# A change to a kernel

A Trainium2 kernel in Tile. Each change is traced through the code before it is run; then its result is given, and at the end why.

## The inputs

From the reference program:

~~~python
kernel_name = 'mk_hybrid_d2_jaxref_r8_9e3780'
~~~

The reference program's inputs, by name, type and shape:

~~~text
L0_attn_a_x: float32 [4, 256, 256]
L0_attn_a_Wk: float32 [256, 256]
L0_attn_a_bk: float32 [256]
L0_attn_a_Wv: float32 [256, 256]
L0_attn_a_bv: float32 [256]
L0_attn_a_Wr: float32 [256, 256]
L0_attn_a_br: float32 [256]
L0_attn_a_Wo: float32 [256, 256]
L0_attn_a_bo: float32 [256]
L0_attn_a_tmk: float32 [256]
L0_attn_a_tmv: float32 [256]
L0_attn_a_tmr: float32 [256]
L0_attn_a_u: float32 [256]
L0_attn_a_w: float32 [256]
L0_attn_b_in_proj_w: float32 [1160, 256]
L0_attn_b_conv_w: float32 [640, 4]
L0_attn_b_conv_b: float32 [640]
L0_attn_b_dt_bias: float32 [8]
L0_attn_b_A_log: float32 [8]
L0_attn_b_D: float32 [8]
L0_attn_b_norm_w: float32 [512]
L0_attn_b_out_proj_w: float32 [256, 512]
L0_ffn_wg: float32 [256, 8]
L0_ffn_W: float32 [8, 256, 256]
L0_ffn_b: float32 [8, 256]
L1_attn_a_Wq: float32 [256, 256]
L1_attn_a_Wk: float32 [256, 64]
L1_attn_a_Wv: float32 [256, 64]
L1_attn_a_Wo: float32 [256, 256]
L1_attn_a_bo: float32 [256]
L1_attn_b_Wq: float32 [256, 256]
L1_attn_b_Wkv: float32 [256, 128]
L1_attn_b_Wo: float32 [256, 256]
L1_attn_b_bo: float32 [256]
L1_ffn_router_w: float32 [32, 256]
L1_ffn_gate_w: float32 [32, 96, 256]
L1_ffn_up_w: float32 [32, 96, 256]
L1_ffn_down_w: float32 [32, 256, 96]
~~~

## The kernel

This version passes the check below.

~~~python
from contextlib import ExitStack
import concourse.bass as bass
import concourse.tile as tile
from concourse import mybir
from concourse.masks import make_identity
from concourse._compat import with_exitstack
F32 = mybir.dt.float32
I32 = mybir.dt.int32
U32 = mybir.dt.uint32
AF = mybir.ActivationFunctionType
ALU = mybir.AluOpType
AX = mybir.AxisListType
PSUM = bass.MemoryType.PSUM
P = 128
D = 256
NC = D // P
NG = 2
TG = 512
S = 256
NT = TG // P
E0 = 8
E1 = 32
I1 = 96
TOPK = 4
NH, HP, NS = 8, 64, 64
DI = NH * HP
AH, AG, AD = 16, 4, 16
NEG = -1e30
@with_exitstack
def two_blocks(ctx: ExitStack, tc: tile.TileContext, a: dict, out: bass.AP):
    nc = tc.nc
    const = ctx.enter_context(tc.tile_pool(name="const", bufs=1))
    small = ctx.enter_context(tc.tile_pool(name="small", bufs=3))
    com = ctx.enter_context(tc.tile_pool(name="com", bufs=2))
    ps = ctx.enter_context(tc.tile_pool(name="ps", bufs=5, space=PSUM))
    psa = ctx.enter_context(tc.tile_pool(name="psa", bufs=3, space=PSUM))
    def mm_tile(name, parts=P):
        return ps.tile([P, 512], F32, tag="mm", name=name)[:parts]
    def acc_tile(name):
        return psa.tile([P, 512], F32, tag="acc", name=name)
    def load(name, shape, pool, eng=None):
        t = pool.tile(shape, F32, tag=name, name=f"{name}_sb")
        (eng or nc.sync).dma_start(t, a[name])
        return t
    x = []
    xin = a["x"].rearrange("(g t p) d -> g p t d", g=NG, p=P)
    xout = out.rearrange("(g t p) d -> g p t d", g=NG, p=P)
    for g in range(NG):
        xg = const.tile([P, NT, D], F32, tag=f"x{g}", name=f"x{g}")
        for t in range(NT):
            nc.sync.dma_start(xg[:, t, :], xin[g, :, t, :])
        x.append(xg)
    ident = const.tile([P, P], F32, tag="ident", name="ident")
    make_identity(nc, ident)
    neghalf = const.tile([P, NT], F32, tag="neghalf", name="neghalf")
    nc.gpsimd.memset(neghalf, -0.5)
    vec = load("vec", [P, NC, 8], const, nc.scalar)
    row = const.tile([P, 3 * D + 3 * NH], F32, tag="row", name="row")
    nc.scalar.dma_start(row, a["row"].partition_broadcast(P))
    bo0, bo1a, bo1b = (row[:, i * D:(i + 1) * D] for i in range(3))
    dtb, alog, dres = (row[:, 3 * D + i * NH:3 * D + (i + 1) * NH] for i in range(3))
    def rsqrt(dst, src, n):
        nc.gpsimd.tensor_tensor(dst, src, neghalf[:, :n], ALU.pow)
    def layernorm_T(g, name, dst):
        xg = x[g]
        st = small.tile([P, NT, 6], F32, tag="bnst", name=f"st_{name}")
        mv = small.tile([P, NT, 2], F32, tag="bnmv", name=f"mv_{name}")
        for t in range(NT):
            nc.vector.bn_stats(st[:, t, :], xg[:, t, :])
            nc.vector.bn_aggr(mv[:, t, :], st[:, t, :])
        var = small.tile([P, NT], F32, tag="var", name=f"var_{name}")
        nc.vector.tensor_scalar(var, mv[:, :, 1], 1e-5, None, ALU.add)
        rstd = small.tile([P, NT], F32, tag="rstd", name=f"rstd_{name}")
        rsqrt(rstd, var, NT)
        xn = com.tile([P, NT, D], F32, tag="xn", name=f"xn_{name}")
        for t in range(NT):
            nc.vector.tensor_scalar(
                xn[:, t, :], xg[:, t, :], mv[:, t, 0:1], rstd[:, t:t + 1],
                ALU.subtract, ALU.mult)
        for c in range(NC):
            pt = mm_tile(f"pt_{name}_{c}")
            for t in range(NT):
                nc.tensor.transpose(
                    pt[:, t * P:(t + 1) * P], xn[:, t, c * P:(c + 1) * P], ident)
            d = dst(c)
            nc.scalar.copy(d, pt.rearrange("p (b s) -> p b s", b=2) if len(d.shape) == 3 else pt)
    def normed(g, name):
        xnT = com.tile([P, NC, TG], F32, tag="xnT", name=f"xnT_{name}")
        layernorm_T(g, name, lambda c: xnT[:, c, :])
        return xnT
    def project(dst, w, rhs, n=NC):
        for c in range(n):
            nc.tensor.matmul(dst, w(c), rhs(c), start=(c == 0), stop=(c == n - 1))
    def add_row(g, r):
        nc.gpsimd.tensor_tensor(
            x[g], x[g], r.unsqueeze(1).to_broadcast([P, NT, D]), ALU.add)
    def project_out(g, t, name, lhs, w, n):
        po = mm_tile(f"po_{name}_{t}")
        project(po[:, :D], lhs, w, n)
        nc.vector.tensor_tensor(x[g][:, t, :], po[:, :D], x[g][:, t, :], ALU.add)
    def l0_attn_a(pool, wpool):
        wk, wv, wr, wo = (
            load(n, [P, NC, D], wpool, nc.scalar if i % 2 else nc.sync)
            for i, n in enumerate(("L0a_Wk", "L0a_Wv", "L0a_Wr", "L0a_Wo")))
        tm = vec[:, :, 0:3]
        bk, bv, br, u, w = (vec[:, :, i] for i in range(3, 8))
        omt = const.tile([P, NC, 3], F32, tag="omt", name="omt")
        nc.vector.tensor_scalar(omt, tm, -1.0, 1.0, ALU.mult, ALU.add)
        bku = const.tile([P, NC], F32, tag="bku", name="bku")
        nc.vector.tensor_tensor(bku, bk, u, ALU.add)
        bkuw = const.tile([P, NC], F32, tag="bkuw", name="bkuw")
        nc.vector.tensor_tensor(bkuw, bku, w, ALU.subtract)
        negw = const.tile([P, NC], F32, tag="negw", name="negw")
        nc.vector.tensor_scalar(negw, w, -1.0, None, ALU.mult)
        mixed = []
        for g in range(NG):
            xp = pool.tile([P, NC, 2, S + 1], F32, tag="xp", name=f"xp_{g}")
            nc.gpsimd.memset(xp[:, :, :, 0:1], 0.0)
            layernorm_T(g, f"a0_{g}", lambda c: xp[:, c, :, 1:S + 1])
            add_row(g, bo0)
            mix = []
            for j in range(3):
                m = pool.tile([P, NC, 2, S], F32, tag=f"mix{j}", name=f"mix{j}_{g}")
                for c in range(NC):
                    tmp = pool.tile([P, 2, S], F32, tag="mixtmp", name=f"mixtmp_{g}_{j}_{c}")
                    nc.scalar.activation(
                        tmp, xp[:, c, :, 0:S], AF.Copy, scale=omt[:, c, j:j + 1])
                    nc.vector.scalar_tensor_tensor(
                        m[:, c], xp[:, c, :, 1:S + 1], tm[:, c, j:j + 1], tmp,
                        ALU.mult, ALU.add)
                m = m.rearrange("p c b s -> p c (b s)")
                if j == 2:
                    nc.scalar.activation(m, m, AF.Silu)
                mix.append(m)
            mixed.append(mix)
        for g in range(NG):
            mk, mv_, mr = mixed[g]
            yT = pool.tile([P, NC, TG], F32, tag="yT", name=f"yT_{g}")
            for e in range(NC):
                es = slice(e * P, (e + 1) * P)
                def new(n):
                    return pool.tile([P, 2, S], F32, tag=n, name=f"{n}_{g}_{e}")
                def flat(t):
                    return t.rearrange("p b s -> p (b s)")
                pk = mm_tile(f"pk_{g}_{e}")
                project(pk, lambda c: wk[:, c, es], lambda c: mk[:, c, :])
                top, low = new("top"), new("low")
                nc.vector.tensor_scalar(
                    flat(top), pk, bku[:, e:e + 1], w[:, e:e + 1], ALU.add, ALU.max)
                nc.vector.tensor_scalar(
                    flat(low), pk, bkuw[:, e:e + 1], 0.0, ALU.add, ALU.min)
                nc.scalar.activation(top, top, AF.Exp, bias=negw[:, e:e + 1], scale=-1.0)
                nc.scalar.activation(low, low, AF.Exp)
                pv = mm_tile(f"pv_{g}_{e}")
                project(pv, lambda c: wv[:, c, es], lambda c: mv_[:, c, :])
                ev = new("ev")
                nc.vector.scalar_tensor_tensor(
                    flat(ev), pv, bv[:, e:e + 1], flat(low), ALU.add, ALU.mult)
                sa, sb = new("sa"), new("sb")
                for b in range(2):
                    nc.vector.tensor_tensor_scan(
                        sa[:, b, :], top[:, b, :], ev[:, b, :], 0.0, ALU.mult, ALU.add)
                    nc.vector.tensor_tensor_scan(
                        sb[:, b, :], top[:, b, :], low[:, b, :], 0.0, ALU.mult, ALU.add)
                rb = new("rb")
                nc.vector.reciprocal(flat(rb), flat(sb))
                nc.gpsimd.tensor_tensor(sa, sa, rb, ALU.mult)
                pr = mm_tile(f"pr_{g}_{e}")
                project(pr, lambda c: wr[:, c, es], lambda c: mr[:, c, :])
                nc.vector.scalar_tensor_tensor(
                    yT[:, e, :], pr, br[:, e:e + 1], flat(sa), ALU.add, ALU.mult)
            for t in range(NT):
                project_out(g, t, f"a0_{g}", lambda c: yT[:, c, t * P:(t + 1) * P],
                            lambda c: wo[:, c, :], NC)
    def l0_ffn(name, wg, W, b, desc):
        for g in range(NG):
            xnT = normed(g, f"{name}_{g}")
            pl = mm_tile(f"pl_{name}_{g}")[:, :NT * E0].rearrange("p (t e) -> p t e", e=E0)
            for t in range(NT):
                project(pl[:, t, :], lambda c: xnT[:, c, t * P:(t + 1) * P],
                        lambda c: wg[:, c, :])
            def new(n, w=E0):
                return small.tile([P, NT, w], F32, tag=f"f0{n}", name=f"{n}_{name}_{g}")
            mx = new("mx", 1)
            nc.vector.tensor_reduce(mx, pl, AX.X, ALU.max)
            ls = new("ls")
            nc.vector.tensor_tensor(ls, pl, mx.to_broadcast([P, NT, E0]), ALU.subtract)
            ex = new("ex")
            nc.scalar.activation(ex, ls, AF.Exp)
            sm = new("sm", 1)
            nc.vector.tensor_reduce(sm, ex, AX.X, ALU.add)
            pm = new("pm", 1)
            nc.vector.tensor_reduce(pm, ex, AX.X, ALU.max)
            nc.vector.reciprocal(sm, sm)
            nc.vector.tensor_tensor(pm, pm, sm, ALU.mult)
            key = new("key")
            nc.vector.scalar_tensor_tensor(
                key, ls, 0.0, desc.unsqueeze(1).to_broadcast([P, NT, E0]),
                ALU.is_ge, ALU.mult)
            km = new("km", 1)
            nc.vector.tensor_reduce(km, key, AX.X, ALU.max)
            comb = new("comb")
            nc.vector.tensor_tensor(comb, key, km.to_broadcast([P, NT, E0]), ALU.is_equal)
            nc.vector.tensor_tensor(comb, comb, pm.to_broadcast([P, NT, E0]), ALU.mult)
            pc = mm_tile(f"pc_{name}_{g}", E0)
            for t in range(NT):
                nc.tensor.transpose(pc[:, t * P:(t + 1) * P], comb[:, t, :], ident)
            cT = small.tile([E0, TG], F32, tag="f0cT", name=f"cT_{name}_{g}")
            nc.scalar.copy(cT, pc)
            for t in range(NT):
                for pr in range(E0 // 2):
                    pe = mm_tile(f"pe_{name}_{g}_{t}_{pr}")
                    project(pe, lambda c: xnT[:, c, t * P:(t + 1) * P],
                            lambda c: W[:, c, pr * 512:(pr + 1) * 512])
                    for h in range(2):
                        e = 2 * pr + h
                        nc.vector.scalar_tensor_tensor(
                            x[g][:, t, :], pe[:, h * D:(h + 1) * D], comb[:, t, e:e + 1],
                            x[g][:, t, :], ALU.mult, ALU.add)
                project_out(g, t, f"{name}_{g}", lambda c: cT[:, t * P:(t + 1) * P],
                            lambda c: b, 1)
    def l0_attn_b(pool, win, wout, cw, nw, m384, strict, ones):
        negA = const.tile([P, NH], F32, tag="negA", name="negA")
        nc.scalar.activation(negA, alog, AF.Exp)
        nc.vector.tensor_scalar(negA, negA, -1.0, None, ALU.mult)
        tiles = [(DI + j * P, P) for j in range(4)] + [(2 * DI, NS), (2 * DI + NS, NS)]
        keep = []
        for g in range(NG):
            xnT = normed(g, f"b0_{g}")
            hT = []
            for j, (col, m) in enumerate(tiles):
                pcv = mm_tile(f"pcv_{g}_{j}", m)
                project(pcv, lambda c: win[:, c, col:col + m], lambda c: xnT[:, c, :])
                pcv = pcv.rearrange("p (b s) -> p b s", b=2)
                cv = pool.tile([P, 2, S], F32, tag=f"cv{j}", name=f"cv{j}_{g}")[:m]
                nc.scalar.activation(
                    cv, pcv, AF.Identity, scale=cw[:m, j, 3:4], bias=cw[:m, j, 4:5])
                for k in range(3):
                    sh = 3 - k
                    nc.vector.scalar_tensor_tensor(
                        cv[:, :, sh:], pcv[:, :, :S - sh], cw[:m, j, k:k + 1],
                        cv[:, :, sh:], ALU.mult, ALU.add)
                nc.scalar.activation(cv, cv, AF.Silu)
                hT.append(cv.rearrange("p b s -> p (b s)"))
            pd = mm_tile(f"pd_{g}")[:, :NT * NH].rearrange("p (t h) -> p t h", h=NH)
            sg = pool.tile([P, NT, DI], F32, tag="sg", name=f"sg_{g}")
            for t in range(NT):
                project(pd[:, t, :], lambda c: xnT[:, c, t * P:(t + 1) * P],
                        lambda c: win[:, c, 2 * DI + 2 * NS:])
            v = small.tile([P, NT, NH], F32, tag="dtv", name=f"dtv_{g}")
            nc.vector.tensor_tensor(
                v, pd, dtb.unsqueeze(1).to_broadcast([P, NT, NH]), ALU.add)
            for t in range(NT):
                pg = mm_tile(f"pg_{g}_{t}")
                project(pg, lambda c: xnT[:, c, t * P:(t + 1) * P], lambda c: win[:, c, :DI])
                nc.scalar.activation(sg[:, t, :], pg, AF.Silu)
            keep.append((hT, v, sg))
        steps = []
        for g in range(NG):
            v = keep[g][1]
            def new(n):
                return small.tile([P, NT, NH], F32, tag=f"dt{n}", name=f"dt{n}_{g}")
            z, w1, ln, eq, dt, ad = (new(n) for n in ("z", "w1", "ln", "eq", "dt", "ad"))
            nc.scalar.activation(z, v, AF.Abs)
            nc.scalar.activation(z, z, AF.Exp, scale=-1.0)
            nc.vector.tensor_scalar(w1, z, 1.0, None, ALU.add)
            nc.scalar.activation(ln, w1, AF.Ln)
            nc.vector.tensor_scalar(eq, w1, 1.0, None, ALU.is_equal)
            nc.vector.tensor_tensor(ln, ln, eq, ALU.add)
            nc.vector.scalar_tensor_tensor(w1, w1, -1.0, eq, ALU.add, ALU.add)
            nc.vector.reciprocal(w1, w1)
            nc.vector.tensor_tensor(ln, ln, w1, ALU.mult)
            nc.vector.tensor_tensor(ln, ln, z, ALU.mult)
            nc.vector.scalar_tensor_tensor(dt, v, 0.0, ln, ALU.max, ALU.add)
            nc.vector.tensor_tensor(
                ad, dt, negA.unsqueeze(1).to_broadcast([P, NT, NH]), ALU.mult)
            steps.append((dt, ad))
        for g in range(NG):
            hT, _, sg = keep[g]
            dt, ad = steps[g]
            hdt = pool.tile([P, NT, NH, HP], F32, tag="hdt", name=f"hdt_{g}")
            hd = pool.tile([P, NT, NH, HP], F32, tag="hd", name=f"hd_{g}")
            for t in range(NT):
                ph = mm_tile(f"ph_{g}_{t}")
                for j in range(4):
                    nc.tensor.transpose(
                        ph[:, j * P:(j + 1) * P], hT[j][:, t * P:(t + 1) * P], ident)
                ph = ph.rearrange("p (h q) -> p h q", h=NH)
                nc.vector.tensor_tensor(
                    hdt[:, t], ph, dt[:, t, :].unsqueeze(2).to_broadcast([P, NH, HP]), ALU.mult)
                nc.vector.tensor_tensor(
                    hd[:, t], ph, dres.unsqueeze(2).to_broadcast([P, NH, HP]), ALU.mult)
            for b in range(2):
                s0, s1 = b * S, b * S + P
                BT, CT = hT[4], hT[5]
                pG = mm_tile(f"pG_{g}_{b}")
                nc.tensor.matmul(pG[:, :S], BT[:, s0:s0 + P], CT[:, s0:s0 + S],
                                 start=True, stop=True)
                nc.tensor.matmul(pG[:, S:S + P], BT[:, s1:s1 + P], CT[:, s1:s1 + P],
                                 start=True, stop=True)
                Gm = pool.tile([P, S + P], F32, tag="Gm", name=f"Gm_{g}_{b}")
                nc.vector.tensor_tensor(Gm, pG[:, :S + P], m384, ALU.mult)
                pY = [acc_tile(f"pY{i}_{g}_{b}") for i in range(2)]
                def apply(h, L):
                    hs = slice(h * HP, (h + 1) * HP)
                    nc.tensor.matmul(pY[0][:, hs], L[:, :P], hdt[:, 2 * b, h, :],
                                     start=True, stop=True)
                    nc.tensor.matmul(pY[1][:, hs], L[:, P:S], hdt[:, 2 * b, h, :],
                                     start=True, stop=False)
                    nc.tensor.matmul(pY[1][:, hs], L[:, S:], hdt[:, 2 * b + 1, h, :],
                                     start=False, stop=True)
                behind = []
                for h in range(NH):
                    n = f"{g}_{b}_{h}"
                    au = pool.tile([P, S + P], F32, tag="au", name=f"au_{n}", bufs=4)
                    nc.gpsimd.tensor_scalar(
                        au[:, :S], m384[:, :S], ad[:, 2 * b, h:h + 1], None, ALU.mult)
                    nc.gpsimd.tensor_scalar(
                        au[:, S:], m384[:, S:], ad[:, 2 * b + 1, h:h + 1], None, ALU.mult)
                    pS = mm_tile(f"pS_{n}")
                    nc.tensor.matmul(pS[:, :S], strict, au[:, :S], start=True, stop=False)
                    nc.tensor.matmul(pS[:, P:S], ones, au[:, S:], start=False, stop=True)
                    nc.tensor.matmul(pS[:, S:S + P], strict, au[:, S:], start=True, stop=True)
                    L = pool.tile([P, S + P], F32, tag="L", name=f"L_{n}", bufs=4)
                    nc.scalar.activation(L, pS[:, :S + P], AF.Exp)
                    nc.vector.tensor_tensor(L, L, Gm, ALU.mult)
                    behind.append((h, L))
                    if len(behind) > 2:
                        apply(*behind.pop(0))
                for h, L in behind:
                    apply(h, L)
                ss = small.tile([P, 2], F32, tag="ss", name=f"ss_{g}_{b}")
                yf = pool.tile([P, 2, DI], F32, tag="yf", name=f"yf_{g}_{b}")
                for i in range(2):
                    t = 2 * b + i
                    nc.vector.tensor_tensor(
                        yf[:, i, :], pY[i], hd[:, t].rearrange("p h q -> p (h q)"), ALU.add)
                    nc.gpsimd.tensor_tensor(yf[:, i, :], yf[:, i, :], sg[:, t, :], ALU.mult)
                    sq = pool.tile([P, DI], F32, tag="sq", name=f"sq_{g}_{b}_{i}")
                    nc.scalar.activation(
                        sq, yf[:, i, :], AF.Square, accum_out=ss[:, i:i + 1])
                rs = small.tile([P, 2], F32, tag="rs", name=f"rs_{g}_{b}")
                nc.vector.tensor_scalar(ss, ss, 1.0 / DI, 1e-6, ALU.mult, ALU.add)
                rsqrt(rs, ss, 2)
                yfT = pool.tile([P, 4, S], F32, tag="yfT", name=f"yfT_{g}_{b}")
                for cc in range(2):
                    pt = mm_tile(f"pyt_{g}_{b}_{cc}")
                    for k in range(2):
                        c = 2 * cc + k
                        for i in range(2):
                            nc.tensor.transpose(
                                pt[:, k * S + i * P:k * S + (i + 1) * P],
                                yf[:, i, c * P:(c + 1) * P], ident)
                    for k in range(2):
                        c = 2 * cc + k
                        nc.scalar.activation(
                            yfT[:, c, :], pt[:, k * S:(k + 1) * S], AF.Copy,
                            scale=nw[:, c:c + 1])
                for i in range(2):
                    t = 2 * b + i
                    po = mm_tile(f"pob_{g}_{t}")
                    project(po[:, :D], lambda c: yfT[:, c, i * P:(i + 1) * P],
                            lambda c: wout[:, c, :], 4)
                    nc.vector.scalar_tensor_tensor(
                        x[g][:, t, :], po[:, :D], rs[:, i:i + 1], x[g][:, t, :],
                        ALU.mult, ALU.add)
    def l1_attn(name, pool, wq, wk, wv, wo, bo, head, biased):
        for g in range(NG):
            xnT = normed(g, f"{name}_{g}")
            add_row(g, bo)
            qT = pool.tile([P, AG, TG], F32, tag="qT", name=f"qT_{name}_{g}")
            for c in range(AH // AG):
                pq = mm_tile(f"pq_{name}_{g}_{c}")
                project(pq, lambda k: wq[:, k, c, :], lambda k: xnT[:, k, :])
                nc.scalar.activation(qT[:, c, :], pq, AF.Copy, scale=AD ** -0.5)
            pk = mm_tile(f"pk_{name}_{g}")
            project(pk, lambda k: wk[:, k, :], lambda k: xnT[:, k, :])
            kT = pool.tile([P, TG], F32, tag="kT", name=f"kT_{name}_{g}")
            nc.vector.tensor_copy(kT, pk)
            pv = mm_tile(f"pv_{name}_{g}")
            for t in range(NT):
                project(pv[:, t * 64:(t + 1) * 64], lambda k: xnT[:, k, t * P:(t + 1) * P],
                        lambda k: wv[:, k, :])
            v = pool.tile([P, NT, AG, AD], F32, tag="v", name=f"v_{name}_{g}")
            nc.vector.tensor_copy(
                v.rearrange("p t g d -> p (t g d)"), pv[:, :NT * AG * AD])
            def begin(b, qt):
                pctx = acc_tile(f"pctx_{name}_{g}_{b}_{qt}")
                rsum = small.tile([P, AH], F32, tag="rsum", name=f"rsum_{name}_{g}_{b}_{qt}")
                return pctx, rsum
            def weigh(b, qt, s, pctx, rsum):
                nk = qt + 1
                per = 4 // nk
                q0 = b * S + qt * P
                strip = slice(32 * s, 32 * s + 32)
                pr = pool.tile([P, 4, nk * P], F32, tag=f"pr{nk}",
                               name=f"pr_{name}_{g}_{b}_{qt}_{s}", bufs=4)
                nmx = small.tile([P, 4], F32, tag="nmx",
                                 name=f"nmx_{name}_{g}_{b}_{qt}_{s}", bufs=6)
                for c0 in range(0, 4, per):
                    n = f"{name}_{g}_{b}_{qt}_{s}_{c0}"
                    pS = mm_tile(f"pS_{n}").rearrange("p (c k) -> p c k", c=per)
                    for i in range(per):
                        nc.tensor.matmul(
                            pS[:, i, :], qT[strip, c0 + i, q0:q0 + P],
                            kT[strip, b * S:b * S + nk * P], start=True, stop=True)
                    biased(qt, s, c0, pr[:, c0:c0 + per, :], pS)
                    nc.vector.tensor_reduce(
                        nmx[:, c0:c0 + per], pr[:, c0:c0 + per, :], AX.X, ALU.max,
                        negate=True)
                for c in range(4):
                    h = head(c, s)
                    nc.scalar.activation(
                        pr[:, c, :], pr[:, c, :], AF.Exp, bias=nmx[:, c:c + 1],
                        accum_out=rsum[:, h:h + 1])
                return pr
            def gather(b, qt, s, pctx, pr):
                nk = qt + 1
                prT = []
                for kt in range(nk):
                    n = f"{name}_{g}_{b}_{qt}_{s}_{kt}"
                    pT = mm_tile(f"pT_{n}")
                    for c in range(4):
                        nc.tensor.transpose(
                            pT[:, c * P:(c + 1) * P], pr[:, c, kt * P:(kt + 1) * P], ident)
                    T = pool.tile([P, 4, P], F32, tag="prT", name=f"prT_{n}", bufs=4)
                    Tf = T.rearrange("p c q -> p (c q)")
                    if (s + kt) % 2:
                        nc.scalar.copy(Tf, pT)
                    else:
                        nc.vector.tensor_copy(Tf, pT)
                    prT.append(T)
                for c in range(4):
                    h = head(c, s)
                    for kt in range(nk):
                        nc.tensor.matmul(
                            pctx[:, h * AD:(h + 1) * AD], prT[kt][:, c, :],
                            v[:, 2 * b + kt, s, :], start=(kt == 0), stop=(kt == nk - 1))
            def finish(b, qt, pctx, rsum):
                n = f"{name}_{g}_{b}_{qt}"
                nc.vector.reciprocal(rsum, rsum)
                cx = pool.tile([P, AH, AD], F32, tag="cx", name=f"cx_{n}")
                nc.vector.tensor_tensor(
                    cx, pctx[:, :D].rearrange("p (h d) -> p h d", h=AH),
                    rsum.unsqueeze(2).to_broadcast([P, AH, AD]), ALU.mult)
                cxf = cx.rearrange("p h d -> p (h d)")
                pc = mm_tile(f"pcT_{n}")
                for c in range(NC):
                    nc.tensor.transpose(
                        pc[:, c * P:(c + 1) * P], cxf[:, c * P:(c + 1) * P], ident)
                cT = pool.tile([P, NC * P], F32, tag="cT", name=f"cT_{n}")
                nc.scalar.copy(cT, pc[:, :NC * P])
                project_out(g, 2 * b + qt, f"{name}_{g}", lambda c: cT[:, c * P:(c + 1) * P],
                            lambda c: wo[:, c, :], NC)
            behind = []
            def step():
                (b, qt, s, pctx, rsum), pr = behind.pop(0)
                gather(b, qt, s, pctx, pr)
                if s == AG - 1:
                    finish(b, qt, pctx, rsum)
            for b in range(2):
                for qt in range(2):
                    pctx, rsum = begin(b, qt)
                    for s in range(AG):
                        unit = (b, qt, s, pctx, rsum)
                        behind.append((unit, weigh(*unit)))
                        if len(behind) > 2:
                            step()
            while behind:
                step()
    def l1_ffn(name, pool, rw, gw, uw, dw, iota):
        work = []
        for g in range(NG):
            xnT = normed(g, f"{name}_{g}")
            pl = mm_tile(f"pl_{name}_{g}")[:, :NT * E1].rearrange("p (t e) -> p t e", e=E1)
            for t in range(NT):
                project(pl[:, t, :], lambda c: xnT[:, c, t * P:(t + 1) * P],
                        lambda c: rw[:, c, :])
            mx = small.tile([P, NT, 1], F32, tag="f1mx", name=f"mx_{name}_{g}")
            nc.vector.tensor_reduce(mx, pl, AX.X, ALU.max)
            ex = small.tile([P, NT, E1], F32, tag="f1ex", name=f"ex_{name}_{g}")
            nc.vector.tensor_tensor(ex, pl, mx.to_broadcast([P, NT, E1]), ALU.subtract)
            nc.scalar.activation(ex, ex, AF.Exp)
            m8 = small.tile([P, NT, 8], F32, tag="f1m8", name=f"m8_{name}_{g}")
            i8 = small.tile([P, NT, 8], U32, tag="f1i8", name=f"i8_{name}_{g}")
            for t in range(NT):
                nc.vector.max(m8[:, t, :], ex[:, t, :])
                nc.vector.max_index(i8[:, t, :], m8[:, t, :], ex[:, t, :])
            f8 = small.tile([P, NT, 8], F32, tag="f1f8", name=f"f8_{name}_{g}")
            nc.vector.tensor_copy(f8, i8)
            wt = small.tile([P, NT, E1], F32, tag="f1wt", name=f"wt_{name}_{g}")
            for t in range(NT):
                nc.vector.tensor_scalar(
                    wt[:, t, :], iota, f8[:, t, 0:1], None, ALU.is_equal)
                for j in range(1, TOPK):
                    nc.vector.scalar_tensor_tensor(
                        wt[:, t, :], iota, f8[:, t, j:j + 1], wt[:, t, :],
                        ALU.is_equal, ALU.add)
            nc.vector.tensor_tensor(wt, wt, ex, ALU.mult)
            sm = small.tile([P, NT, 1], F32, tag="f1sm", name=f"sm_{name}_{g}")
            nc.vector.tensor_reduce(sm, wt, AX.X, ALU.add)
            nc.vector.reciprocal(sm, sm)
            nc.vector.tensor_tensor(wt, wt, sm.to_broadcast([P, NT, E1]), ALU.mult)
            work.append((xnT, wt))
        def inner(g, e):
            xnT = work[g][0]
            pg = mm_tile(f"pg_{name}_{g}_{e}", I1)
            project(pg, lambda c: gw[:, c, e, :], lambda c: xnT[:, c, :])
            pu = mm_tile(f"pu_{name}_{g}_{e}", I1)
            project(pu, lambda c: uw[:, c, e, :], lambda c: xnT[:, c, :])
            h = pool.tile([P, TG], F32, tag="hf", name=f"h_{name}_{g}_{e}")[:I1]
            nc.scalar.activation(h, pg, AF.Silu)
            nc.vector.tensor_tensor(h, h, pu, ALU.mult)
            return h
        def outer(g, e, h):
            wt = work[g][1]
            for tt in range(NT // 2):
                po = acc_tile(f"pd_{name}_{g}_{e}_{tt}")
                for k in range(2):
                    t = 2 * tt + k
                    nc.tensor.matmul(
                        po[:, k * D:(k + 1) * D], h[:, t * P:(t + 1) * P], dw[:, e, :],
                        start=True, stop=True)
                for k in range(2):
                    t = 2 * tt + k
                    nc.vector.scalar_tensor_tensor(
                        x[g][:, t, :], po[:, k * D:(k + 1) * D], wt[:, t, e:e + 1],
                        x[g][:, t, :], ALU.mult, ALU.add)
        ahead = None
        for g in range(NG):
            for e in range(E1):
                h = inner(g, e)
                if ahead is not None:
                    outer(*ahead)
                ahead = (g, e, h)
        outer(*ahead)
    with ExitStack() as l0:
        w0 = l0.enter_context(tc.tile_pool(name="w0", bufs=1))
        with tc.tile_pool(name="a0", bufs=2) as pool:
            l0_attn_a(pool, w0)
        wg = load("L0f_wg", [P, NC, E0], w0, nc.scalar)
        eb = load("L0f_b", [E0, D], w0, nc.scalar)
        W = w0.tile([P, NC, E0 * D], F32, tag="L0f_W", name="L0f_W_sb")
        for pr in range(4):
            nc.sync.dma_start(W[:, :, pr * 512:(pr + 1) * 512], a["L0f_W"][:, :, pr * 512:(pr + 1) * 512])
        win = load("L0b_in", [P, NC, 2 * DI + 2 * NS + NH], w0)
        wout = load("L0b_out", [P, 4, D], w0)
        cw = load("L0b_conv", [P, 6, 5], w0, nc.scalar)
        nw = load("L0b_norm", [P, 4], w0, nc.scalar)
        di = w0.tile([P, E0], I32, tag="di", name="di")
        nc.gpsimd.iota(di, pattern=[[-1, E0]], base=E0, channel_multiplier=0)
        desc = w0.tile([P, E0], F32, tag="desc", name="desc")
        nc.vector.tensor_copy(desc, di)
        ones = w0.tile([P, P], F32, tag="ones", name="ones")
        nc.gpsimd.memset(ones, 1.0)
        m384 = w0.tile([P, S + P], F32, tag="m384", name="m384")
        nc.gpsimd.memset(m384, 1.0)
        for lo in (0, S):
            nc.gpsimd.affine_select(
                m384[:, lo:lo + P], m384[:, lo:lo + P], pattern=[[1, P]],
                compare_op=ALU.is_ge, fill=0.0, base=0, channel_multiplier=-1)
        strict = w0.tile([P, P], F32, tag="strict", name="strict")
        nc.gpsimd.affine_select(
            strict, ones, pattern=[[-1, P]], compare_op=ALU.is_gt, fill=0.0,
            base=0, channel_multiplier=1)
        wa, wb = (
            [load(f"L1{l}_Wq", [P, NC, AG, P], const), load(f"L1{l}_Wk", [P, NC, P], const),
             load(f"L1{l}_Wv", [P, NC, AG * AD], const), load(f"L1{l}_Wo", [P, NC, D], const)]
            for l in "ab")
        l0_ffn("f00", wg, W, eb, desc)
        with tc.tile_pool(name="b0", bufs=2) as pool:
            l0_attn_b(pool, win, wout, cw, nw, m384, strict, ones)
        l0_ffn("f01", wg, W, eb, desc)
    w1 = ctx.enter_context(tc.tile_pool(name="w1", bufs=1))
    act = ctx.enter_context(tc.tile_pool(name="act", bufs=2))
    rw = load("L1f_router", [P, NC, E1], w1)
    gw = w1.tile([P, NC, E1, I1], F32, tag="gw", name="gw")
    uw = w1.tile([P, NC, E1, I1], F32, tag="uw", name="uw")
    dw = w1.tile([I1, E1, D], F32, tag="dw", name="dw")
    for e in range(0, E1, 8):
        es = slice(e, e + 8)
        nc.sync.dma_start(gw[:, :, es, :], a["L1f_gate"][:, :, es, :])
        nc.sync.dma_start(uw[:, :, es, :], a["L1f_up"][:, :, es, :])
        nc.sync.dma_start(dw[:, es, :], a["L1f_down"][:, es, :])
    ii = w1.tile([P, S], I32, tag="ii", name="ii")
    nc.gpsimd.iota(ii[:, :E1], pattern=[[1, E1]], base=0, channel_multiplier=0)
    iota = w1.tile([P, E1], F32, tag="iota", name="iota")
    nc.vector.tensor_copy(iota, ii[:, :E1])
    cm = []
    for qt in range(2):
        n = (qt + 1) * P
        m = w1.tile([P, n], F32, tag=f"cm{qt}", name=f"cm{qt}")
        nc.gpsimd.memset(m, 0.0)
        nc.gpsimd.affine_select(
            m, m, pattern=[[-1, n]], compare_op=ALU.is_ge, fill=NEG,
            base=qt * P, channel_multiplier=1)
        cm.append(m)
    df = []
    for qt in range(2):
        n = (qt + 1) * P
        nc.gpsimd.iota(ii[:, :n], pattern=[[1, n]], base=-qt * P, channel_multiplier=-1)
        m = w1.tile([P, n], F32, tag=f"df{qt}", name=f"df{qt}")
        nc.vector.tensor_copy(m, ii[:, :n])
        nc.gpsimd.affine_select(
            m, m, pattern=[[-1, n]], compare_op=ALU.is_ge, fill=NEG,
            base=qt * P, channel_multiplier=1)
        df.append(m)
    def causal(qt, s, c0, to, of):
        nc.vector.tensor_tensor(
            to, of, cm[qt].unsqueeze(1).to_broadcast(list(to.shape)), ALU.add)
    def alibi(qt, s, c0, to, of):
        for i in range(to.shape[1]):
            slope = float((2.0 ** -0.5) ** ((c0 + i) * AG + s + 1))
            nc.vector.scalar_tensor_tensor(
                to[:, i, :], df[qt], slope, of[:, i, :], ALU.mult, ALU.add)
    l1_attn("a1", act, *wa, bo1a, lambda c, s: s * 4 + c, causal)
    l1_ffn("f10", act, rw, gw, uw, dw, iota)
    l1_attn("b1", act, *wb, bo1b, lambda c, s: c * AG + s, alibi)
    l1_ffn("f11", act, rw, gw, uw, dw, iota)
    for g in range(NG):
        for t in range(NT):
            nc.sync.dma_start(xout[g, :, t, :], x[g][:, t, :])
def _chunks(w, k=P):
    import numpy as np
    return np.ascontiguousarray(np.moveaxis(w.reshape(w.shape[0] // k, k, *w.shape[1:]), 1, 0))
def _layout(i):
    import numpy as np
    f = {}
    f["x"] = np.ascontiguousarray(i["L0_attn_a_x"].reshape(NG * TG, D))
    f["vec"] = _chunks(np.stack(
        [i[f"L0_attn_a_{n}"] for n in ("tmk", "tmv", "tmr", "bk", "bv", "br", "u", "w")], axis=1))
    f["row"] = np.concatenate(
        [i[n] for n in ("L0_attn_a_bo", "L1_attn_a_bo", "L1_attn_b_bo", "L0_attn_b_dt_bias",
                        "L0_attn_b_A_log", "L0_attn_b_D")])
    for n in ("Wk", "Wv", "Wr", "Wo"):
        f[f"L0a_{n}"] = _chunks(i[f"L0_attn_a_{n}"].T)
    f["L0f_wg"] = _chunks(i["L0_ffn_wg"])
    f["L0f_W"] = _chunks(i["L0_ffn_W"].transpose(2, 0, 1).reshape(D, E0 * D))
    f["L0f_b"] = i["L0_ffn_b"]
    f["L0b_in"] = _chunks(i["L0_attn_b_in_proj_w"].T)
    f["L0b_out"] = _chunks(i["L0_attn_b_out_proj_w"].T)
    f["L0b_norm"] = _chunks(i["L0_attn_b_norm_w"])
    cv = np.concatenate([i["L0_attn_b_conv_w"], i["L0_attn_b_conv_b"][:, None]], axis=1)
    conv = np.zeros((P, 6, 5), np.float32)
    conv[:, :4] = _chunks(cv[:DI])
    conv[:NS, 4] = cv[DI:DI + NS]
    conv[:NS, 5] = cv[DI + NS:]
    f["L0b_conv"] = conv
    def padded(w):
        p = np.zeros((*w.shape[:-1], 32), np.float32)
        p[..., :AD] = w
        return p
    wq = i["L1_attn_a_Wq"].reshape(D, AG, 4, AD).transpose(0, 2, 1, 3)
    f["L1a_Wq"] = _chunks(padded(wq).reshape(D, 4, P))
    f["L1a_Wk"] = _chunks(padded(i["L1_attn_a_Wk"].reshape(D, AG, AD)).reshape(D, P))
    f["L1a_Wv"] = _chunks(i["L1_attn_a_Wv"])
    f["L1a_Wo"] = _chunks(i["L1_attn_a_Wo"])
    f["L1b_Wq"] = _chunks(padded(i["L1_attn_b_Wq"].reshape(D, 4, AG, AD)).reshape(D, 4, P))
    kv = i["L1_attn_b_Wkv"]
    f["L1b_Wk"] = _chunks(padded(kv[:, :AG * AD].reshape(D, AG, AD)).reshape(D, P))
    f["L1b_Wv"] = _chunks(kv[:, AG * AD:])
    f["L1b_Wo"] = _chunks(i["L1_attn_b_Wo"])
    f["L1f_router"] = _chunks(i["L1_ffn_router_w"].T)
    f["L1f_gate"] = _chunks(i["L1_ffn_gate_w"].transpose(2, 0, 1))
    f["L1f_up"] = _chunks(i["L1_ffn_up_w"].transpose(2, 0, 1))
    f["L1f_down"] = i["L1_ffn_down_w"].transpose(2, 0, 1)
    return {n: np.ascontiguousarray(v) for n, v in f.items()}
def kernel(**inputs):
    import numpy as np
    import concourse.bacc as bacc
    from concourse.bass_utils import run_bass_kernel_spmd
    laid = _layout({n: np.asarray(v) for n, v in inputs.items()})
    nc = bacc.Bacc("TRN2", target_bir_lowering=False, num_devices=1)
    arrays, args = {}, {}
    for name, v in laid.items():
        arrays[f"in_{name}"] = v
        args[name] = nc.dram_tensor(
            f"in_{name}", v.shape, mybir.dt.from_np(v.dtype), kind="ExternalInput").ap()
    out = nc.dram_tensor("out_0", (NG * TG, D), F32, kind="ExternalOutput").ap()
    with tile.TileContext(nc) as tc:
        two_blocks(tc, args, out)
    r = run_bass_kernel_spmd(nc, [arrays], core_ids=[0])
    return r.results[0]["out_0"].reshape(4, S, D)
~~~

## The check

Each version is built for the chip and then run in the instruction-level simulator with its race detector on. The run must end, and the outputs must be finite and agree with the reference within bounds. A version can fail by a data race, a semaphore race, a deadlock, NaN or inf, wrong values, a read of memory that it has not written, or a refusal by the build. The simulator fills memory that was never written with NaN and refuses most reads of bytes that still belong to an earlier tile. Tile gives a tile its slot at its first write; tiles of one tag take their slots in the order in which the code first writes them, while other ready work may be reordered; a deadlock over slots is found when the kernel is built.

## Change 1, to the kernel above

~~~diff
--- before.py
+++ after.py
@@ -32,8 +32,8 @@
     const = ctx.enter_context(tc.tile_pool(name="const", bufs=1))
     small = ctx.enter_context(tc.tile_pool(name="small", bufs=3))
     com = ctx.enter_context(tc.tile_pool(name="com", bufs=2))
-    ps = ctx.enter_context(tc.tile_pool(name="ps", bufs=5, space=PSUM))
-    psa = ctx.enter_context(tc.tile_pool(name="psa", bufs=3, space=PSUM))
+    ps = ctx.enter_context(tc.tile_pool(name="ps", bufs=6, space=PSUM))
+    psa = ctx.enter_context(tc.tile_pool(name="psa", bufs=2, space=PSUM))
     def mm_tile(name, parts=P):
         return ps.tile([P, 512], F32, tag="mm", name=name)[:parts]
     def acc_tile(name):
@@ -364,7 +364,8 @@
                     nc.vector.scalar_tensor_tensor(
                         x[g][:, t, :], po[:, :D], rs[:, i:i + 1], x[g][:, t, :],
                         ALU.mult, ALU.add)
-    def l1_attn(name, pool, wq, wk, wv, wo, bo, head, biased):
+    def l1_attn(name, pool, wq, wk, wv, wo, bo, head, fix):
+        tri, zero, kaug, slope, vaug, nmx = fix
         for g in range(NG):
             xnT = normed(g, f"{name}_{g}")
             add_row(g, bo)
@@ -372,102 +373,114 @@
             for c in range(AH // AG):
                 pq = mm_tile(f"pq_{name}_{g}_{c}")
                 project(pq, lambda k: wq[:, k, c, :], lambda k: xnT[:, k, :])
-                nc.scalar.activation(qT[:, c, :], pq, AF.Copy, scale=AD ** -0.5)
+                if slope is None:
+                    nc.scalar.activation(qT[:, c, :], pq, AF.Copy, scale=AD ** -0.5)
+                else:
+                    nc.scalar.activation(
+                        qT[:, c, :], pq, AF.Identity, scale=AD ** -0.5, bias=slope[:, c:c + 1])
             pk = mm_tile(f"pk_{name}_{g}")
             project(pk, lambda k: wk[:, k, :], lambda k: xnT[:, k, :])
             kT = pool.tile([P, TG], F32, tag="kT", name=f"kT_{name}_{g}")
-            nc.vector.tensor_copy(kT, pk)
+            nc.vector.tensor_tensor(
+                kT.rearrange("p (b s) -> p b s", b=2), pk.rearrange("p (b s) -> p b s", b=2),
+                kaug.unsqueeze(1).to_broadcast([P, 2, S]), ALU.add)
             pv = mm_tile(f"pv_{name}_{g}")
             for t in range(NT):
                 project(pv[:, t * 64:(t + 1) * 64], lambda k: xnT[:, k, t * P:(t + 1) * P],
                         lambda k: wv[:, k, :])
-            v = pool.tile([P, NT, AG, AD], F32, tag="v", name=f"v_{name}_{g}")
+            v = vaug[g]
             nc.vector.tensor_copy(
-                v.rearrange("p t g d -> p (t g d)"), pv[:, :NT * AG * AD])
-            def begin(b, qt):
-                pctx = acc_tile(f"pctx_{name}_{g}_{b}_{qt}")
-                rsum = small.tile([P, AH], F32, tag="rsum", name=f"rsum_{name}_{g}_{b}_{qt}")
-                return pctx, rsum
-            def weigh(b, qt, s, pctx, rsum):
+                v[:, :, :, :AD],
+                pv[:, :NT * AG * AD].rearrange("p (t g d) -> p t g d", t=NT, g=AG))
+            def peak(u, b, qt):
+                n = f"{name}_{g}_{b}_{qt}"
                 nk = qt + 1
+                w = nk * P
+                q0 = b * S + qt * P
+                mx = nmx[u % len(nmx)]
                 per = 4 // nk
-                q0 = b * S + qt * P
-                strip = slice(32 * s, 32 * s + 32)
-                pr = pool.tile([P, 4, nk * P], F32, tag=f"pr{nk}",
-                               name=f"pr_{name}_{g}_{b}_{qt}_{s}", bufs=4)
-                nmx = small.tile([P, 4], F32, tag="nmx",
-                                 name=f"nmx_{name}_{g}_{b}_{qt}_{s}", bufs=6)
                 for c0 in range(0, 4, per):
-                    n = f"{name}_{g}_{b}_{qt}_{s}_{c0}"
-                    pS = mm_tile(f"pS_{n}").rearrange("p (c k) -> p c k", c=per)
+                    banks = [mm_tile(f"pS_{n}_{c0}_{s}") for s in range(AG)]
                     for i in range(per):
+                        for s in range(AG):
+                            strip = slice(32 * s, 32 * s + 32)
+                            nc.tensor.matmul(
+                                banks[s][:, i * w:(i + 1) * w], qT[strip, c0 + i, q0:q0 + P],
+                                kT[strip, b * S:b * S + w], start=True, stop=True)
+                    for s in range(AG):
+                        for i in range(per):
+                            junk = pool.tile([P, S], F32, tag="junk", name=f"junk_{n}_{c0}_{s}_{i}", bufs=1)
+                            col = 32 * s + AD
+                            nc.vector.tensor_tensor_reduce(
+                                out=junk[:, :w], in0=banks[s][:, i * w:(i + 1) * w],
+                                in1=tri[:, S - w:], scale=1.0, scalar=NEG, op0=ALU.add,
+                                op1=ALU.max, accum_out=mx[:, c0 + i, col:col + 1])
+                pT = mm_tile(f"pm_{n}")
+                for c in range(4):
+                    nc.tensor.transpose(pT[:, c * P:(c + 1) * P], mx[:, c, :], ident)
+                qm = pool.tile([P, AG, P], F32, tag="qm", name=f"qm_{n}")
+                nc.vector.tensor_tensor(
+                    qm, pT.rearrange("p (c q) -> p c q", c=AG), qT[:, :, q0:q0 + P], ALU.add)
+                return qm
+            def weigh(b, qt, qm):
+                n = f"{name}_{g}_{b}_{qt}"
+                pc = acc_tile(f"pctx_{n}")
+                for kt in range(qt + 1):
+                    k0 = b * S + kt * P
+                    banks = [mm_tile(f"pST_{n}_{kt}_{s}") for s in range(AG)]
+                    for s in range(AG):
+                        strip = slice(32 * s, 32 * s + 32)
                         nc.tensor.matmul(
-                            pS[:, i, :], qT[strip, c0 + i, q0:q0 + P],
-                            kT[strip, b * S:b * S + nk * P], start=True, stop=True)
-                    biased(qt, s, c0, pr[:, c0:c0 + per, :], pS)
-                    nc.vector.tensor_reduce(
-                        nmx[:, c0:c0 + per], pr[:, c0:c0 + per, :], AX.X, ALU.max,
-                        negate=True)
-                for c in range(4):
-                    h = head(c, s)
-                    nc.scalar.activation(
-                        pr[:, c, :], pr[:, c, :], AF.Exp, bias=nmx[:, c:c + 1],
-                        accum_out=rsum[:, h:h + 1])
-                return pr
-            def gather(b, qt, s, pctx, pr):
-                nk = qt + 1
-                prT = []
-                for kt in range(nk):
-                    n = f"{name}_{g}_{b}_{qt}_{s}_{kt}"
-                    pT = mm_tile(f"pT_{n}")
-                    for c in range(4):
-                        nc.tensor.transpose(
-                            pT[:, c * P:(c + 1) * P], pr[:, c, kt * P:(kt + 1) * P], ident)
-                    T = pool.tile([P, 4, P], F32, tag="prT", name=f"prT_{n}", bufs=4)
-                    Tf = T.rearrange("p c q -> p (c q)")
-                    if (s + kt) % 2:
-                        nc.scalar.copy(Tf, pT)
-                    else:
-                        nc.vector.tensor_copy(Tf, pT)
-                    prT.append(T)
-                for c in range(4):
-                    h = head(c, s)
-                    for kt in range(nk):
+                            banks[s], kT[strip, k0:k0 + P],
+                            qm[strip].rearrange("p c q -> p (c q)"), start=True, stop=True)
+                    ps_ = []
+                    for s in range(AG):
+                        pT = pool.tile([P, AG, P], F32, tag="pT", name=f"pT_{n}_{kt}_{s}", bufs=8)
+                        nc.scalar.activation(pT.rearrange("p c q -> p (c q)"), banks[s], AF.Exp)
+                        if kt == qt:
+                            nc.gpsimd.affine_select(
+                                pT, pT, pattern=[[0, AG], [1, P]], compare_op=ALU.is_ge,
+                                fill=zero, base=0, channel_multiplier=-1)
+                        ps_.append(pT)
+                    for s in range(AG):
                         nc.tensor.matmul(
-                            pctx[:, h * AD:(h + 1) * AD], prT[kt][:, c, :],
-                            v[:, 2 * b + kt, s, :], start=(kt == 0), stop=(kt == nk - 1))
-            def finish(b, qt, pctx, rsum):
+                            pc[32 * s:32 * s + 32, :], v[:, 2 * b + kt, s, :],
+                            ps_[s].rearrange("p c q -> p (c q)"),
+                            start=(kt == 0), stop=(kt == qt))
+                return pc
+            def finish(b, qt, pc):
                 n = f"{name}_{g}_{b}_{qt}"
-                nc.vector.reciprocal(rsum, rsum)
+                cu = pool.tile([P, AG, P], F32, tag="cu", name=f"cu_{n}")
+                nc.scalar.copy(cu.rearrange("p c q -> p (c q)"), pc)
+                pu = mm_tile(f"pu_{n}")
+                for c in range(AG):
+                    nc.tensor.transpose(pu[:, c * P:(c + 1) * P], cu[:, c, :], ident)
+                pu = pu.rearrange("p (c s e) -> p c s e", c=AG, s=AG)
+                rs = small.tile([P, AG, AG, 1], F32, tag="rs4", name=f"rs4_{n}")
+                nc.vector.reciprocal(rs, pu[:, :, :, AD:AD + 1])
                 cx = pool.tile([P, AH, AD], F32, tag="cx", name=f"cx_{n}")
+                order = "p (s c) d -> p c s d" if head(0, 1) == 4 else "p (c s) d -> p c s d"
                 nc.vector.tensor_tensor(
-                    cx, pctx[:, :D].rearrange("p (h d) -> p h d", h=AH),
-                    rsum.unsqueeze(2).to_broadcast([P, AH, AD]), ALU.mult)
+                    cx.rearrange(order, s=AG), pu[:, :, :, :AD],
+                    rs.to_broadcast([P, AG, AG, AD]), ALU.mult)
                 cxf = cx.rearrange("p h d -> p (h d)")
-                pc = mm_tile(f"pcT_{n}")
+                pcT = mm_tile(f"pcT_{n}")
                 for c in range(NC):
                     nc.tensor.transpose(
-                        pc[:, c * P:(c + 1) * P], cxf[:, c * P:(c + 1) * P], ident)
+                        pcT[:, c * P:(c + 1) * P], cxf[:, c * P:(c + 1) * P], ident)
                 cT = pool.tile([P, NC * P], F32, tag="cT", name=f"cT_{n}")
-                nc.scalar.copy(cT, pc[:, :NC * P])
+                nc.scalar.copy(cT, pcT[:, :NC * P])
                 project_out(g, 2 * b + qt, f"{name}_{g}", lambda c: cT[:, c * P:(c + 1) * P],
                             lambda c: wo[:, c, :], NC)
-            behind = []
-            def step():
-                (b, qt, s, pctx, rsum), pr = behind.pop(0)
-                gather(b, qt, s, pctx, pr)
-                if s == AG - 1:
-                    finish(b, qt, pctx, rsum)
-            for b in range(2):
-                for qt in range(2):
-                    pctx, rsum = begin(b, qt)
-                    for s in range(AG):
-                        unit = (b, qt, s, pctx, rsum)
-                        behind.append((unit, weigh(*unit)))
-                        if len(behind) > 2:
-                            step()
-            while behind:
-                step()
+            units = [(b, qt) for b in range(2) for qt in range(2)]
+            qms, pcs = {}, {}
+            for i in range(len(units) + 2):
+                if i < len(units):
+                    qms[i] = peak(i, *units[i])
+                if 0 <= i - 1 < len(units):
+                    pcs[i - 1] = weigh(*units[i - 1], qms.pop(i - 1))
+                if i >= 2:
+                    finish(*units[i - 2], pcs.pop(i - 2))
     def l1_ffn(name, pool, rw, gw, uw, dw, iota):
         work = []
         for g in range(NG):
@@ -586,36 +599,50 @@
     nc.gpsimd.iota(ii[:, :E1], pattern=[[1, E1]], base=0, channel_multiplier=0)
     iota = w1.tile([P, E1], F32, tag="iota", name="iota")
     nc.vector.tensor_copy(iota, ii[:, :E1])
-    cm = []
-    for qt in range(2):
-        n = (qt + 1) * P
-        m = w1.tile([P, n], F32, tag=f"cm{qt}", name=f"cm{qt}")
-        nc.gpsimd.memset(m, 0.0)
+    tri = w1.tile([P, S], F32, tag="tri", name="tri")
+    nc.gpsimd.memset(tri, 0.0)
+    nc.gpsimd.affine_select(
+        tri, tri, pattern=[[-1, S]], compare_op=ALU.is_ge, fill=NEG, base=P,
+        channel_multiplier=1)
+    zero = nc.gpsimd.to_reg(0.0)
+    unit = w1.tile([P, 32], F32, tag="unit", name="unit")
+    nc.vector.tensor_reduce(unit, ident.rearrange("p (s r) -> p r s", s=AG), AX.X, ALU.add)
+    nc.gpsimd.iota(ii, pattern=[[1, S]], base=0, channel_multiplier=0)
+    kaug = w1.tile([P, S], F32, tag="kaug", name="kaug")
+    nc.vector.tensor_copy(kaug, ii)
+    nc.vector.tensor_scalar(
+        kaug, kaug, unit[:, AD + 1:AD + 2], unit[:, AD:AD + 1], ALU.mult, ALU.subtract)
+    kblk = kaug.rearrange("p (j r) -> p j r", r=32)[:, 1:, :]
+    nc.vector.tensor_tensor(
+        kblk, kblk, unit[:, AD + 2:AD + 9].unsqueeze(2).to_broadcast([P, 7, 32]), ALU.add)
+    slope = w1.tile([P, AG], F32, tag="slope", name="slope")
+    nc.gpsimd.memset(slope, 0.0)
+    for c in range(4):
+        for s in range(AG):
+            nc.gpsimd.affine_select(
+                slope[:, c:c + 1], slope[:, c:c + 1], pattern=[[0, 1]],
+                compare_op=ALU.not_equal, fill=float((2.0 ** -0.5) ** (c * AG + s + 1)),
+                base=-(32 * s + AD + 1), channel_multiplier=1)
+    vaug, nmx = [], []
+    for g in range(NG):
+        t = w1.tile([P, NT, AG, 32], F32, tag=f"vaug{g}", name=f"vaug{g}")
+        nc.gpsimd.memset(t, 0.0)
+        nc.gpsimd.memset(t[:, :, :, AD:AD + 1], 1.0)
+        vaug.append(t)
+    for i in range(4):
+        t = w1.tile([P, AG, P], F32, tag=f"nmx{i}", name=f"nmx{i}")
+        nc.gpsimd.memset(t, 0.0)
+        far = t.rearrange("p c (s r) -> p (c s) r", s=AG)[:, :, AD + 2:AD + 9]
+        nc.gpsimd.memset(far, -1e4)
         nc.gpsimd.affine_select(
-            m, m, pattern=[[-1, n]], compare_op=ALU.is_ge, fill=NEG,
-            base=qt * P, channel_multiplier=1)
-        cm.append(m)
-    df = []
-    for qt in range(2):
-        n = (qt + 1) * P
-        nc.gpsimd.iota(ii[:, :n], pattern=[[1, n]], base=-qt * P, channel_multiplier=-1)
-        m = w1.tile([P, n], F32, tag=f"df{qt}", name=f"df{qt}")
-        nc.vector.tensor_copy(m, ii[:, :n])
-        nc.gpsimd.affine_select(
-            m, m, pattern=[[-1, n]], compare_op=ALU.is_ge, fill=NEG,
-            base=qt * P, channel_multiplier=1)
-        df.append(m)
-    def causal(qt, s, c0, to, of):
-        nc.vector.tensor_tensor(
-            to, of, cm[qt].unsqueeze(1).to_broadcast(list(to.shape)), ALU.add)
-    def alibi(qt, s, c0, to, of):
-        for i in range(to.shape[1]):
-            slope = float((2.0 ** -0.5) ** ((c0 + i) * AG + s + 1))
-            nc.vector.scalar_tensor_tensor(
-                to[:, i, :], df[qt], slope, of[:, i, :], ALU.mult, ALU.add)
-    l1_attn("a1", act, *wa, bo1a, lambda c, s: s * 4 + c, causal)
+            far, far, pattern=[[0, 16], [32, 7]], compare_op=ALU.is_ge, fill=0.0,
+            base=31 - (i % 2) * P, channel_multiplier=-1)
+        nmx.append(t)
+    l1_attn("a1", act, *wa, bo1a, lambda c, s: s * 4 + c,
+            (tri, zero, kaug, None, vaug, nmx))
     l1_ffn("f10", act, rw, gw, uw, dw, iota)
-    l1_attn("b1", act, *wb, bo1b, lambda c, s: c * AG + s, alibi)
+    l1_attn("b1", act, *wb, bo1b, lambda c, s: c * AG + s,
+            (tri, zero, kaug, slope, vaug, nmx))
     l1_ffn("f11", act, rw, gw, uw, dw, iota)
     for g in range(NG):
         for t in range(NT):
~~~

### Trace

1. The diff, in order.
- Pools: `ps` goes from 5 to 6 banks, `psa` from 3 to 2.
- `l1_attn` signature: `biased` becomes `fix`, which holds `tri, zero, kaug, slope, vaug, nmx`.
- qT gains a slope bias, kT gains `kaug`, and v is written into a persistent `vaug[g]`.
- `peak`: scores by strip into four `mm` tiles, a row maximum into `mx` by `tensor_tensor_reduce`, a transpose, and `qm`.
- `weigh`: transposed scores, Exp, `affine_select`, then a product into `pc` by column quadrants.
- `finish`: `cu`, transposes `pu`, reciprocal `rs4`, `cx`. A three-stage driver loop follows.
- Setup: `cm`/`df` and both closures go; `tri`, `unit`, `kaug`, `slope`, `vaug0/1` and `nmx0..3` come in `w1`, and `zero` from `nc.gpsimd.to_reg(0.0)`. The calls change.

2. PSUM banks. 6+2 = 8 banks of 2 KiB, which is all there are. Every `mm` and `acc` tile is [P,512] F32, one bank.

3. Slots and deadlock. Can `peak` starve? With qt=0, per=4, one round takes four `mm` tiles. With qt=1, per=2, the second round takes four more, two of them from slots that the first round's reductions free. Those reductions wait only for matmuls and other work earlier in the code. `weigh` takes four, freed by Exp into `pT` (8 slots; four per kt, at most eight per unit), and the `pc` matmuls release `pT`. Is `pc` short with two slots? Trip i=2: `weigh` of unit 1 while pcs[0] is live makes two, then `finish` of unit 0 frees one. Trip i=3: pcs[1] and pcs[2], the same. Last trip i=5: only `finish` of unit 3. `qm` with 2 slots: `peak(i)` allocates while qms[i-1] is live, two. `junk` has one slot, with a single VectorE write and no read. No cycle appears.

4. Row tiles. The inner loop writes `banks[s]` from `strip = slice(32 * s, 32 * s + 32)`, so each row tile has its own bank. The Trainium skill's PSUM page says that two row tiles writing one bank × quadrant collide; that does not occur here or in `banks[s]` of `weigh`. Each score matmul has start and stop True over its own columns (i*w, at most 512), so a later bit clear loses no sum.

5. Column quadrants. `pc[32 * s:32 * s + 32, :]` takes v[:, t, s, :] as a [128,32] stationary operand and 512 moving columns. With qt=1 four groups are open in one bank between kt=0 and kt=1. Does start of s=1 clear s=0? The zero region is bank × written quadrant, and each group owns quadrant s. Closed by `pc[32 * s:32 * s + 32, :]`.

6. Augmented rows. `unit[p,r]` sums ident over s, so it is 1 where p%32==r. `kaug` = key*unit17 − unit16: row 16 holds −1, row 17 the key number. `kblk` (7 blocks of 32) adds 1 in row 18+j' for keys of block j'+1. Wk and Wq are padded with zeros past 16, so kT rows 16–24 equal kaug, and qT rows 16+ are 0 except row 17 = slope in b1. `slope` fills p = 32s+17 with exponent c*AG+s+1, the old value. The old bias was slope*(k−q); the new is slope*k, a shift constant along the row, which softmax cancels.

7. Maximum and mask. `tri` keeps 0 where P+p−x ≥ 0. w=256: key ≤ 128+p, right for qt=1. w=128 uses columns 128+k: k ≤ p, right. The maximum goes to `mx[:, c0 + i, col:col + 1]`, col=32s+16; the transpose puts it in row 32s+16, where kT has −1, so the score minus the maximum results.
Far rows: −1e4 stays where 31−128(i%2)−p+32j' ≥ 0, that is where block start 32(j'+1) > q. The first trip, qt=0, p=0, j'=0: 31 ≥ 0, masked, key 32 > 0. For qt=1, j'=3, p=0: −1, not masked, key 128 = q. For j'=4, p=31: 0, masked, 160 > 159. Index u%4 has parity qt, since units run (0,0),(0,1),(1,0),(1,1). Future keys inside q's own block have no −1e4: at most 31*0.707 ≈ 22 extra in the exponent, plus the difference of raw scores, which for such attention inputs should stay far below fp32 overflow. The `affine_select` then keeps only q−p ≥ 0 and replaces the others.

8. Initialised memory. `nmx` is memset whole before use, and every col 32s+16 for all c is written per unit (c0+i runs over 0..3). `vaug` is zeroed, with 1 in column 16; `:AD` is rewritten each time. `junk` is never read. `pc` is written over all four quadrants before `cu` reads it. All `pu` columns are written by four transposes.

9. `finish`. cu partition is 32s+e, so pu has (c s e). Column 16 is the sum of the exponentials, positive because the maximal key gives exp(0). a1: head(0,1)=4, giving `"p (s c) d -> p c s d"`, h=4s+c. b1: 1, giving (c s). Both agree with the head lambdas. Output needs three free dimensions, inputs merge to two. One PSUM input each in this, in `qm`, in the kT add and in the reduction; GpSimd touches only SBUF.

10. SBUF space, tight, so in bytes with 32 B rounding. const: 8192 x, 512, 3168 row, 256 of small ones, 15360 L1 weights = 27488. com 16384. small: 5376×3 = 16128. w1: 82176 for weights and router, 1152 for ii/iota, 2208 for tri, unit, kaug, slope, 4096 vaug, 8192 nmx = 97824. act: qT 16384, kT 4096, junk 1024, qm 4096, pT 16384, cu 4096, cx 2048, cT 2048, hf 4096 = 54272. Total 212096. The skill's SBUF page gives about 208 KiB usable, about 212,800 bytes: about 700 to spare. The same sum for the passing kernel is 210080. It fits, if little else is reserved.

11. Remaining legality. `tensor_tensor_reduce` with op0 add and op1 max and `fill=zero` from `nc.gpsimd.to_reg(0.0)` are builder forms not seen elsewhere in the code; the Trainium skill does not say how the builder treats them. Arguments are coherent in shape: in0 and in1 are both [P,w], accum_out [P,1]. The repeated `mx`, `vaug` and `ii` rewrites are accesses that Tile orders by tile history.

12. Weighing. No race, slot cycle, wrong index or unwritten read was found. The riskiest accesses are the four open groups in one `pc` bank, closed by `pc[32 * s:32 * s + 32, :]` taking one quadrant each, and the space sum with about 700 bytes left. The forecast is a pass; if it fails, a refusal by the build over space or over the register fill is the likeliest.

Verdict before the run: it passes the check (chance of passing: 77 in 100).

### Result

The version passed the check. It also gave the right result on a Trainium2 chip.

## Why change 1 passed

A near version produced NaN or inf:

~~~text
NonfiniteError: dt.float32@pST_b1_0_0_0_0_0_4709_set:[[512, 128], [1, 512]]_acted has 5 nonfinite elements, 0.00762939453125%
~~~

From that version to this one:

~~~diff
--- before.py
+++ after.py
@@ -606,13 +606,14 @@
         channel_multiplier=1)
     zero = nc.gpsimd.to_reg(0.0)
-    e16 = w1.tile([P, 1], F32, tag="e16", name="e16")
-    e17 = w1.tile([P, 1], F32, tag="e17", name="e17")
-    for e, r in ((e16, AD), (e17, AD + 1)):
-        nc.vector.tensor_reduce(
-            e, ident.rearrange("p (s r) -> p s r", s=AG)[:, :, r], AX.X, ALU.add)
+    unit = w1.tile([P, 32], F32, tag="unit", name="unit")
+    nc.vector.tensor_reduce(unit, ident.rearrange("p (s r) -> p r s", s=AG), AX.X, ALU.add)
     nc.gpsimd.iota(ii, pattern=[[1, S]], base=0, channel_multiplier=0)
     kaug = w1.tile([P, S], F32, tag="kaug", name="kaug")
     nc.vector.tensor_copy(kaug, ii)
-    nc.vector.tensor_scalar(kaug, kaug, e17, e16, ALU.mult, ALU.subtract)
+    nc.vector.tensor_scalar(
+        kaug, kaug, unit[:, AD + 1:AD + 2], unit[:, AD:AD + 1], ALU.mult, ALU.subtract)
+    kblk = kaug.rearrange("p (j r) -> p j r", r=32)[:, 1:, :]
+    nc.vector.tensor_tensor(
+        kblk, kblk, unit[:, AD + 2:AD + 9].unsqueeze(2).to_broadcast([P, 7, 32]), ALU.add)
     slope = w1.tile([P, AG], F32, tag="slope", name="slope")
     nc.gpsimd.memset(slope, 0.0)
@@ -629,7 +630,12 @@
         nc.gpsimd.memset(t[:, :, :, AD:AD + 1], 1.0)
         vaug.append(t)
-    for i in range(3):
+    for i in range(4):
         t = w1.tile([P, AG, P], F32, tag=f"nmx{i}", name=f"nmx{i}")
         nc.gpsimd.memset(t, 0.0)
+        far = t.rearrange("p c (s r) -> p (c s) r", s=AG)[:, :, AD + 2:AD + 9]
+        nc.gpsimd.memset(far, -1e4)
+        nc.gpsimd.affine_select(
+            far, far, pattern=[[0, 16], [32, 7]], compare_op=ALU.is_ge, fill=0.0,
+            base=31 - (i % 2) * P, channel_multiplier=-1)
         nmx.append(t)
     l1_attn("a1", act, *wa, bo1a, lambda c, s: s * 4 + c,
~~~

The easiest place to break was Exp on keys that causality excludes. The row maximum covers allowed keys only, and `affine_select` zeroes the rest only after `nc.scalar.activation(..., banks[s], AF.Exp)`.

In the near version nothing bounded those exponents. The message names `pST_b1_0_0_0_0_0`: layer b1, g, b, qt, kt and s all 0. There c=0 has slope 2^-0.5, about 0.707, so query 0 and key 127 give an ALiBi excess up to 127 × 0.707 ≈ 89.8. This is above the fp32 Exp limit of about 88.7, before raw scores are added. The 5 bad elements of 65536 fit a small corner of the tile; that these are the pairs is likely, since the message gives no positions.

This version puts −1e4 into the `far` columns of `nmx`. The transpose carries them to rows 18 to 24 of each strip, where `kblk` holds 1 for one 32-key block each. Every block starting after the query is pushed to exp ≈ 0. Inside the query's own block the excess is at most 31 × 0.707 ≈ 22. `range(4)` matters too: four buffers make the parity `i % 2` equal qt, which three would not.

The rule that decides it is the checker's refusal of nonfinite values on the way, shown by the message.

The trace in hindsight. The forecast was right. Step 7 decided it: it tested the `far` condition at both values of qt, tied `u % 4` to qt and found the 22 bound. It did not compute the 127 × 0.707 case that the rows prevent.

The space sum recounts to 212096 bytes, about 700 under the limit of about 212,800, and the earlier kernel's to 210080.

Step 7's raw scores that "should stay far below fp32 overflow" was a guess about inputs; the run settles it for the tested ones. The result also settles step 11's doubts, `tensor_tensor_reduce` with add and max and the register fill, and step 10's doubt over space.

To carry over. When a causal mask moves from before Exp to after it, bound the exponent of every excluded key (slope times the largest key distance, plus scores), because a later select does not stop the checker from refusing an inf on the way.
